# A change to a kernel

A Trainium2 kernel in raw Bass. Each change is traced through the code before it is run; then its result is given, and at the end why.

## The inputs

From the reference program:

~~~python
kernel_name = 'mk_adaln_attn_ffn_d1_seqx_r4_95f5b3'
~~~

The reference program's inputs, by name, type and shape:

~~~text
x: float32 [64, 64, 256]
condB_deltat: float32 [64]
itok_B_0_2: int32 [64]
L0_cond_amplitudes: float32 [64]
L0_cond_frequencies: float32 [64]
L0_attn_W_qkv: float32 [768, 256]
L0_attn_W_o: float32 [256, 256]
L0_attn_log_gamma: float32 [16]
L0_cond2_W1: float32 [256, 64]
L0_cond2_b1: float32 [64]
L0_cond2_v: float32 [64]
L0_ffn_clip_x: float32 [1]
L0_ffn_clip_down: float32 [1]
L0_ffn_w_gate: float32 [704, 256]
L0_ffn_w_up: float32 [704, 256]
L0_ffn_w_down: float32 [256, 704]
~~~

## The kernel

This version passes the check below. Parts that the changes do not touch are left out, as marked.

~~~python
from contextlib import ExitStack
import numpy as np
import concourse.bass as bass
from concourse import mybir
ALU = mybir.AluOpType
ACT = mybir.ActivationFunctionType
AX = mybir.AxisListType
F32 = mybir.dt.float32
F32R = mybir.dt.float32r
BF16 = mybir.dt.bfloat16
I32 = mybir.dt.int32
I8 = mybir.dt.int8
P = 128
B, S, D = 64, 64, 256
NH, DK = 16, 16
NA = 64
NI = 704
TOK = B * S
DC = D // P
HC = NH // DC
QR = HC // 2
HW = D // 2
PP = 4
TG = PP * P
G = TOK // TG
NPAIR = TOK // P
IC = -(-NI // P)
# ... lines 28 to 30 left out
NB = TOK // TB
# ... lines 32 to 40 left out
PI_2 = float(np.float32(np.floor((TWO_PI - PI_1) * 2**20) / 2**20))
PI_3 = TWO_PI - PI_1 - PI_2
# ... lines 43 to 49 stand in the diff
    cs_dram = nc.dram_tensor("cs_dram", [2, TOK], F32).ap()
    x1_dram = nc.dram_tensor("x1_dram", [D, TOK], F32).ap()
    x1_u = x1_dram.rearrange("(c p) (n t) -> n p c t", p=P, t=512)
    with ExitStack() as ctx:
        def sb(name, shape, dt=F32):
            return ctx.enter_context(nc.sbuf_tensor(name, shape, dt))
        def sem(name):
            return ctx.enter_context(nc.semaphore(name))
        psum = ctx.enter_context(nc.psum_tensor("psum", [P, 8 * 512], F32))
        bank = [psum[:, 512 * i:512 * i + 512] for i in range(8)]
# ... lines 60 to 65 left out
        vpad = carve(PP * 512).rearrange("p (n k) -> p n k", n=PP)
# ... lines 67 to 70 left out
        xres = carve(PP * D).rearrange("p (n d) -> p n d", n=PP)
        x1 = [carve(PP * D).rearrange("p (n d) -> p n d", n=PP) for _ in range(2)]
        xrot_flat = carve(DC * TG)
        xrot = xrot_flat.rearrange("p (n d) -> p n d", n=PP)
# ... lines 75 to 91 left out
        def raw(rows, cols, dt=F32):
# ... lines 93 to 95 left out
        raw_qkv, raw_o = raw(DC, 3 * D), raw(DC, D)
        raw_gu, raw_d = [raw(IC, D) for _ in range(2)], raw(DC, NI)
        gu_8, d_8 = [raw(IC, D, I8) for _ in range(2)], raw(DC, NI, I8)
# ... lines 99 to 103 left out
        decay = early[:, PP * S:PP * S + NH * S].rearrange("p (h t) -> p h t", h=NH)
        at_d = (PP + NH) * S
        d_ints = early[:, at_d:at_d + DC * NI // 2].bitcast(BF16).rearrange("p (c i) -> p c i", c=DC)
        base = early[:, at_d + DC * NI // 2:at_d + DC * NI // 2 + 5 * S].rearrange("p (k l) -> p k l", k=5)
        xin = sb("xin", [P, PP, D])
        xinT = xin[:, :, :].rearrange("p n d -> p (n d)").rearrange("p (c t) -> p c t", c=DC)
        cs_rows = sb("cs_rows", [P, 2, TG])
        cs_T = sb("cs_T", [2 * NPAIR, P])
        wT, wT_lo = sb("wT", [P, 3, DC, D], F32R), sb("wT_lo", [P, 3, DC, D], F32R)
        woT, woT_lo = sb("woT", [P, DC, D], F32R), sb("woT_lo", [P, DC, D], F32R)
# ... lines 114 to 121 stand in the diff
        dT = sb("dT", [P, IC + 1, D], BF16)
        d_col = sb("d_col", [P, DC])
        ident = sb("ident", [P, P])
        identb = sb("identb", [P, P], BF16)
# ... lines 126 to 142 stand in the diff
        base_n = sb("base_n", [P, 5])
        mean = sb("mean", [P, DC, NH])
        rs = sb("rs", [P, PP * NH])
# ... lines 146 to 148 left out
        g_inv = sb("g_inv", [P, 2, IC])
# ... lines 150 to 155 left out
        gu_ints = [early_ints[:, i * IC * D:(i + 1) * IC * D].rearrange("p (r d) -> p r d", r=IC) for i in range(2)]
        up = xin[:, :, :].rearrange("p n d -> p (n d)")
        silu_2 = silu[:, :, :].rearrange("p (s h) k -> p s (h k)", s=2)
        h_max = sb("h_max", [P, NB, V])
        h_sc = sb("h_sc", [P, 8])
        k_col = sb("k_col", [P, IC])
# ... lines 162 to 168 stand in the diff
        consts = sem("consts")
        base_ok = sem("base_ok")
        zeros = sem("zeros")
        kinds_f = sem("kinds_f")
        mask_c, masks_on = sem("mask_chain"), sem("masks_on")
        xl_ok, yl_ok, wl_ok = sem("xl_ok"), sem("yl_ok"), sem("wl_ok")
        v_rep_ok = sem("v_rep_ok")
        w_ok, wk_ok = sem("w_ok"), sem("wk_ok")
        cs_ok, cs_tr, csT_ok, cs_out, cs_in = (sem(n) for n in ("cs_ok", "cs_tr", "csT_ok", "cs_out", "cs_in"))
        ang_ok, trig_ok, pow_ok = sem("ang_ok"), sem("trig_ok"), sem("pow_ok")
        lg_abs, lg_exp, lg_one, lg_ln, lg_ok = (sem(n) for n in ("lg_abs", "lg_exp", "lg_one", "lg_ln", "lg_ok"))
        dec_arg, dec_exp, dec_ok = sem("dec_arg"), sem("dec_exp"), sem("dec_ok")
        g_sc_ok, d_sc_ok = [sem("gate_sc_ok"), sem("up_sc_ok")], sem("d_sc_ok")
        rot_c, rot_left, rot_half, rot_done = sem("rot_chain"), sem("rot_left"), sem("rot_half"), sem("rot_done")
        xT_tr, xT_ok = sem("xT_tr"), sem("xT_ok")
        k_mm, kT_ok, q_mm, q_ok, pmask_ok = (sem(n) for n in ("k_mm", "kT_ok", "q_mm", "q_ok", "pmask_ok"))
        ksq_ok, var_mm, v_mm, v_ok = (sem(n) for n in ("ksq_ok", "var_mm", "v_mm", "v_ok"))
        attn_c, cond_c = sem("attn_chain"), sem("cond_chain")
        s_mm, dec_done, y_mm, yT_ok, o_mm, x1_done = (sem(n) for n in ("s_mm", "dec_done", "y_mm", "yT_ok", "o_mm", "x1_done"))
        x1T_tr, x1T0_ok, x1T1_ok, w1_mm, tanh_ok, sv_mm = (sem(n) for n in ("x1T_tr", "x1T0_ok", "x1T1_ok", "w1_mm", "tanh_ok", "sv_mm"))
        rs_ok, tables_ok = sem("rs_ok"), sem("tables_ok")
        s_sub, ex_ok, p_ok, p_tr, pT_ok, pl_mm, pl_cp, pl_ok = (sem(n) for n in ("s_sub", "ex_ok", "p_ok", "p_tr", "pT_ok", "pl_mm", "pl_cp", "pl_ok"))
        gu_int, gu_tr, gu_ok, d_int, d_tr, dT_ok = (
            sem(n) for n in ("gu_int", "gu_tr", "gu_ok", "d_int", "d_tr", "dT_ok"))
        xm_ok, xm_all, xs_ok = sem("xm_ok"), sem("xm_all"), sem("xs_ok")
        q8_ok, xq_ok, xq0_ok, g_mm, u_mm, silu_ok = (sem(n) for n in ("q8_ok", "xq_ok", "xq0_ok", "g_mm", "u_mm", "silu_ok"))
        up_ok, h_ok, hl_ok = sem("up_ok"), sem("h_ok"), sem("hl_ok")
        hm_done, hm_ok, hm_all, hs_ok = sem("hm_done"), sem("hm_ok"), sem("hm_all"), sem("hs_ok")
# ... lines 197 to 203 stand in the diff
        K_BANK, Q_BANK, V_BANK = bank[0:2], bank[2:4], bank[0:2]
        scratch = bank[0].rearrange("q (i k) -> q i k", k=PP * NH)
        def o_bank(g, h):
            return bank[(1 if g < G - 1 else 2) + h]
        def x1T_bank(c):
            return bank[2:4] if c < G - 1 else bank[4:6]
# ... lines 210 to 237 left out
                engine.wait_ge(h_ok, own(n, v, last))
        def before(n, v, last):
# ... lines 240 to 267 stand in the diff
            def cosines(g):
                for k in range(2):
                    sp.dma_start(cs_rows[:, k, :], cs_dram[k, bass.ds(TG * g, TG)].partition_broadcast(P)).then_inc(cs_in, 16)
            def residuals(g):
                sp.wait_ge(x1_done, 2 * g)
                sp.dma_start(xres[:, :, :], x_g[g]).then_inc(xres_in, 16)
            def store_x1(c):
# ... lines 275 to 285 stand in the diff
                residuals(g)
                if g + 2 < G:
                    rows(g + 2)
                    cosines(g + 2)
                store_x1(g - 1)
            store_x1(G - 1)
            for u in range(2 * NB):
                if u == 0:
                    sp.wait_ge(x1_out, 16 * G)
                    sp.wait_ge(xq0_ok, 1)
# ... lines 296 to 306 left out
        def _(pool):
            count = [0]
            def link(ins):
                count[0] += 1
                ins.then_inc(pool_c, 1)
                pool.wait_ge(pool_c, count[0])
# ... lines 313 to 316 left out
            link(pool.affine_select(out=ident[:, :], in_=ident[:, :], compare_op=ALU.not_equal, fill=1.0, base=0,
                                    pattern=[[-1, P]], channel_multiplier=1))
            link(pool.affine_select(out=hmask[:, :], in_=hmask[:, :], compare_op=ALU.is_ge, fill=0.0, base=0,
                                    pattern=[[-DK, HC]], channel_multiplier=1))
            link(pool.affine_select(out=hmask[:, :], in_=hmask[:, :], compare_op=ALU.is_ge, fill=0.0, base=DK - 1,
                                    pattern=[[DK, HC]], channel_multiplier=-1))
            for b in range(2):
                half = slice(S * b, S * b + S)
                link(pool.iota(steps[half, :], pattern=[[1, S]], base=0, channel_multiplier=-1,
# ... lines 326 to 341 stand in the diff
                pool.tensor_tensor(rotT[:, 0, :], left, c, ALU.mult).then_inc(rot_c, 1)
                pool.tensor_tensor(rotT[:, 1, :], right, s, ALU.mult).then_inc(rot_c, 1)
                pool.wait_ge(rot_c, 4 * g - 2)
                pool.tensor_tensor(xrotT[:, 0, :], rotT[:, 0, :], rotT[:, 1, :], ALU.subtract).then_inc(rot_half, 1)
                pool.wait_ge(rot_half, g)
                pool.tensor_tensor(rotT[:, 0, :], left, s, ALU.mult).then_inc(rot_c, 1)
                pool.tensor_tensor(rotT[:, 1, :], right, c, ALU.mult).then_inc(rot_c, 1)
                pool.wait_ge(rot_c, 4 * g)
                pool.tensor_tensor(xrotT[:, 1, :], rotT[:, 0, :], rotT[:, 1, :], ALU.add).then_inc(rot_done, 1)
            def low_x(g):
                for k in range(DC):
                    pool.wait_ge(xT_ok, DC * g + k + 1)
                    pool.tensor_tensor(xT_lo[:, k, :], xrotT[:, k, :], xT[:, k, :].bitcast(F32), ALU.subtract).then_inc(xl_ok, 1)
            def allowed(c):
                def by_kind(k):
                    return kind[:, k, PP * c:PP * c + PP].unsqueeze(2).to_broadcast([P, PP, S])
                def cols(k):
# ... lines 359 to 381 stand in the diff
                                        pattern=[[-1, S]], channel_multiplier=1))
                link(pool.affine_select(out=base[half, 1, :], in_=base[half, 1, :], compare_op=ALU.is_ge, fill=0.0, base=0,
                                        pattern=[[1, S]], channel_multiplier=-1))
                link(pool.affine_select(out=base[half, 2, :], in_=base[half, 2, :], compare_op=ALU.not_equal, fill=0.0, base=0,
                                        pattern=[[1, S]], channel_multiplier=-1))
# ... lines 387 to 394 stand in the diff
                if g + 2 < G:
                    rotate(g + 2)
# ... lines 397 to 403 left out
            with pool.Fori(0, NB - 1) as n:
                multiply(n, False)
# ... lines 406 to 422 stand in the diff
                ins.then_inc(act_c, 1)
                act.wait_ge(act_c, count[0])
            def integers(raw, ints_8, ints, inv, signal):
                for r in range(raw.shape[1]):
                    ins = act.activation(ints_8[:, r, :], raw[:, r, :], ACT.Identity, scale=inv[:, r:r + 1])
                link(ins)
                act.activation(ints, ints_8, ACT.Copy).then_inc(signal, 1)
            def up_weights(c):
                act.wait_ge(gu_tr, c + 1)
                o = bank[6 + c][:, :].bitcast(BF16)
                act.activation(gT[1][:, c, :], o[:, 0:NI], ACT.Copy).then_inc(gu_ok, 1)
# ... lines 434 to 449 left out
            def q_copies(g, c):
                act.wait_ge(q_mm, DC * g + c + 1)
                for odd in range(2):
                    act.activation(qblk[:, c, odd, :], Q_BANK[c][:, :], ACT.Identity, scale=pmask[:, odd:odd + 1]).then_inc(q_ok, 1)
# ... lines 454 to 472 left out
            def exponents(c):
                act.wait_ge(s_sub, c + 1)
                act.activation(ex[:, :, :], sm[:, :, :], ACT.Exp).then_inc(ex_ok, 1)
            def pooled_rows(c):
                act.wait_ge(pl_mm, c + 1)
                for b in range(2):
# ... lines 479 to 481 left out
                    act.activation(pool_rows(pooledT, c)[:, b], pool_bank(c)[b].rearrange("q (k p j) -> q k p j", k=DC, j=S),
                                   ACT.Copy).then_inc(pl_cp, 1)
            act.wait_ge(consts, 1)
# ... lines 485 to 507 stand in the diff
                    x1_columns(c, 0)
                    x1_columns(c, 1)
# ... lines 510 to 529 left out
                    down_weights(1)
# ... lines 531 to 539 stand in the diff
            up_weights(0)
# ... lines 541 to 547 left out
            def round_rows(i, k):
                act.activation(q8[:, k, :].rearrange("p (c t) -> p c t", c=DC), pooledT[:, :, bass.ds(512 * i, 512)],
                               ACT.Identity, scale=x_sc[:, 4:5]).then_inc(q8_ok, 1)
# ... lines 551 to 584 left out
            for n in range(NB):
                for v in range(V):
# ... lines 587 to 590 left out
                    act.activation(h8_flat[:, 1024 * v:1024 * v + span(v)], hid_step(n, v), ACT.Identity,
                                   scale=k_col[:, v:v + 1]).then_inc(h8_ok, 1)
        @block.tensor
        def _(pe):
            pe.wait_ge(consts, 1)
            def parts(o, n, hi, lo, w_hi, w_lo, low_ready, signal, stationary_w):
# ... lines 597 to 603 left out
                    last = mm(w_hi, lo, k, stop=(k == n - 1))
# ... lines 605 to 613 stand in the diff
                        for r in range(QR):
                            if c == 1 and p == 0 and b == 0:
                                pe.wait_ge(dec_done, NS * g + r + 1)
                            rows = slice(32 * r, 32 * r + 32)
                            mm = pe.matmul(bank[S_BANK[r]][S * b:S * b + S, p * P:p * P + P], kT[rows, c, t:t + S], qblk[rows, c, :, t:t + S],
                                           start=True, stop=True)
                            if p == PP - 1 and b == 1:
# ... lines 621 to 627 stand in the diff
                for odd in range(2):
                    for b in range(2):
                        rows = slice(S * b, S * b + S)
                        for r in range(QR):
                            at_v = (c * QR + r) * 64 + odd * 32
# ... lines 633 to 649 left out
            def pool_tokens(c):
# ... lines 651 to 663 left out
                for b in range(2):
                    for k in range(DC):
                        for p in range(PP):
                            last = mm(k, p, b)
# ... lines 668 to 673 stand in the diff
                    last.then_inc(x1T_tr, 1)
# ... lines 675 to 681 left out
            def hidden_layer(c):
                pe.wait_ge(ld_small, SMALL)
# ... lines 684 to 698 left out
            def keep_clock(times, o, w, rows):
                for _ in range(times):
                    pe.matmul(o, w[:, :], rows, start=True, stop=True)
# ... lines 702 to 718 left out
            def project_x(g, o, s, j, signal):
                cols = slice(j * P, j * P + P)
                parts(o[j][:, :], DC, lambda k: xT[:, k, :], lambda k: xT_lo[:, k, :], lambda k: wT[:, s, k, cols],
                      lambda k: wT_lo[:, s, k, cols], lambda: pe.wait_ge(xl_ok, DC * g + DC), signal, True)
            def project_half(g, o, s, j, step, signal):
# ... lines 724 to 728 left out
                else:
                    pe.matmul(o[j][:, :], wT_lo[:, s, 1, cols], xT[:, 1, :], start=False, stop=False)
                    pe.wait_ge(xl_ok, DC * g + DC)
                    pe.matmul(o[j][:, :], wT[:, s, 0, cols], xT_lo[:, 0, :], start=False, stop=False)
                    pe.matmul(o[j][:, :], wT[:, s, 1, cols], xT_lo[:, 1, :], start=False, stop=True).then_inc(signal, 1)
            def squares(g, k, half=None):
                if half != 1:
                    pe.wait_ge(ksq_ok, DC * g + k + 1)
                    if k == 0:
                        pe.wait_ge(kT_ok, DC * g + 1)
                for p in range(PP) if half is None else range(2 * half, 2 * half + 2):
                    last = pe.matmul(scratch[:, 0, p * NH + k * HC:p * NH + k * HC + HC], ksq[:, k, p * P:p * P + P], hmask[:, :],
                                     start=True, stop=True)
# ... lines 742 to 774 stand in the diff
                if g == 0:
                    pe.wait_ge(wl_ok, 3)
# ... lines 777 to 789 left out
                if g + 1 < G:
# ... lines 791 to 802 left out
                    project_half(g + 1, K_BANK, 1, 1, 1, k_mm)
# ... lines 804 to 811 stand in the diff
                    project_half(g + 1, Q_BANK, 0, 0, 1, q_mm)
                    squares(g + 1, 0, 1)
                    values(g, 1, 1, 0)
                    project_half(g + 1, Q_BANK, 0, 1, 0, q_mm)
# ... lines 816 to 912 left out
        def _(dve):
            count = [0]
            def link(ins):
                count[0] += 1
                ins.then_inc(dve_c, 1)
                dve.wait_ge(dve_c, count[0])
            dve.memset(v_rep[:, :, :], 0.0).then_inc(dve_c, 1)
            for i in range(2):
# ... lines 921 to 942 stand in the diff
                link(dve.scalar_tensor_tensor(ang[:, 0, :], ang[:, 1, :], -part, ang[:, 0, :], ALU.mult, ALU.add))
            link(dve.tensor_scalar(ang[:, 2, :], ang[:, 0, :], 3.1415925, -3.1415925, ALU.min, ALU.max))
# ... lines 945 to 994 stand in the diff
                dve.reciprocal(inv, amax).then_inc(signal, 1)
            def gu_scales(i):
                dve.wait_ge(ld_gu[i], 16 * 3)
                scales(raw_gu[i], g_sc[:, i, :], g_inv[:, i, :], g_sc_ok[i])
# ... lines 999 to 1005 stand in the diff
                    h = c * HC + 2 * r
                    two_heads = decay[:, h:h + 2, :].rearrange("p h t -> p (h t)").unsqueeze(1).to_broadcast([P, PP, P])
                    dve.tensor_tensor(dec[:, c, r, :, :], bank[S_BANK[r]].rearrange("q (n k) -> q n k", n=PP), two_heads,
                                      ALU.mult).then_inc(dec_done, 1)
            def residual(g, h):
                dve.wait_ge(o_mm, 2 * g + h + 1)
                if h == 0:
                    dve.wait_ge(xres_in, 16 * g + 16)
                two = slice(2 * h, 2 * h + 2)
                dve.tensor_tensor(x1[g % 2][:, two, :], o_bank(g, h).rearrange("q (p d) -> q p d", p=2), xres[:, two, :],
                                  ALU.add).then_inc(x1_done, 1)
            def low_y(g, half):
                for b in range(2):
                    dve.wait_ge(yT_ok, 4 * g + 2 * half + b + 1)
                    dve.tensor_tensor(y_part(yT_lo, b, half), y_psum(b, half), y_part(yT, b, half).bitcast(F32), ALU.subtract).then_inc(yl_ok, 1)
# ... lines 1021 to 1044 left out
            def newton(g):
# ... lines 1046 to 1056 left out
                for n in range(NEWTON):
                    step(dve.tensor_tensor(t, ve, y, ALU.mult))
                    step(dve.scalar_tensor_tensor(t, t, -0.5, y, ALU.mult, ALU.mult))
                    last = dve.scalar_tensor_tensor(y, t, 1.5, y, ALU.add, ALU.mult)
                    if n < NEWTON - 1:
                        step(last)
                last.then_inc(rs_ok, 1)
# ... lines 1064 to 1070 stand in the diff
                dve.tensor_tensor(slots, rows, norm, ALU.mult).then_inc(v_ok, 1)
            def cstep(c, i, ins):
# ... lines 1073 to 1081 left out
            def softmax_weights(c):
# ... lines 1083 to 1088 left out
                dve.tensor_tensor(pn[:, :, :].rearrange("p q (b l) -> p (q b) l", l=S), ex[:, :, :],
                                  sm_c[:, 3, :].unsqueeze(2).to_broadcast([P, PP, S]), ALU.mult).then_inc(p_ok, 1)
            def largest_rows(c):
                dve.wait_ge(pl_cp, 2 * c + 2)
                dve.tensor_reduce(p_max[:, c:c + 1], pooledT[:, :, TG * c:TG * c + TG], AX.XY, ALU.max,
                                  apply_absolute_value=True).then_inc(pl_ok, 1)
            newton(0)
# ... lines 1096 to 1112 stand in the diff
                    largest_rows(c - 1)
# ... lines 1114 to 1125 stand in the diff
                residual(g, 1)
            c = G - 1
# ... lines 1128 to 1199 left out
            for n in range(1, NB):
                for v in range(V):
                    widen(n, v)
                    if v < 4:
# ... lines 1204 to 1213 stand in the diff
    from concourse import mybir as _mybir
# ... lines 1215 to 1222 stand in the diff
    args["out"] = nc.dram_tensor("out_0", (D, TOK), F32, kind="ExternalOutput").ap()
    build(nc, **args)
    r = _run(nc, [arrays], core_ids=[0])
    return _np.ascontiguousarray(_np.asarray(r.results[0]["out_0"]).T).reshape(B, S, D)
~~~

## The check

Each version is built for the chip and then run in the instruction-level simulator with its race detector on. The run must end, and the outputs must be finite and agree with the reference within bounds. A version can fail by a data race, a semaphore race, a deadlock, NaN or inf, wrong values, a read of memory that it has not written, or a refusal by the build. The simulator fills memory that was never written with NaN and refuses most reads of bytes that still belong to an earlier tile.

## Change 1, to the kernel above

~~~diff
--- before.py
+++ after.py
@@ -43,7 +43,7 @@
 ROUND = 1.5 * 2.0**23
 RSQRT_SEED = float(0x5F3759DF)
 NEWTON = 3
-def build(nc, x, x_t, deltat, kinds, amp, freq, w_qkv_t, w_o_t, log_gamma, w1, b1, v, clip_x, clip_down, w_gate, w_up, w_down, out):
+def build(nc, x, x_t, row, kinds, cols, w_qkv_t, w_o_t, w1, w_gate, w_up, w_down, out):
     x_g = x.rearrange("b s d -> (b s) d").rearrange("(g p q) d -> g q p d", p=PP, q=P)
     out_u = out.rearrange("(c p) (n t) -> n p c t", p=P, t=512)
     xt_g = x_t.rearrange("(c p) (g t) -> g p c t", p=P, t=TG)
@@ -114,8 +114,12 @@
         yT, yT_lo = sb("yT", [P, DC, TG], F32R), sb("yT_lo", [P, DC, TG], F32R)
         xT, xT_lo = sb("xT", [P, DC, TG], F32R), sb("xT_lo", [P, DC, TG], F32R)
         w1_sb = sb("w1_sb", [P, DC, NA])
-        b1_col = sb("b1_col", [P, 1])
-        v_col = sb("v_col", [P, 1])
+        cols_sb = sb("cols_sb", [P, 4])
+        f_col, a_col, b1_col, v_col = (cols_sb[:, i:i + 1] for i in range(4))
+        row_sb = sb("row_sb", [P, B + NH + 2])
+        dt_all = row_sb[:, 0:B].rearrange("p (n b) -> p n b", b=2)
+        lg_raw = row_sb[:, B:B + NH]
+        clip = row_sb[:, B + NH:B + NH + 2]
         v_rep = sb("v_rep", [P, 2, S])
         gT = [sb(f"guT{i}", [P, DC, NI], BF16) for i in range(2)]
         gT5 = [sb(f"guT5{i}", [P, DC, 2, P], BF16) for i in range(2)]
@@ -126,17 +130,13 @@
         ones = sb("ones", [P, P])
         hmask = sb("hmask", [P, HC])
         pmask = sb("pmask", [P, 2])
-        dt_all = sb("dt_all", [P, NPAIR, 2])
         dt_b = sb("dt_b", [P, NPAIR])
         kind_i = sb("kind_i", [P, NPAIR, 2], I32)
         kind = sb("kind", [P, 2, NPAIR])
-        f_col = sb("f_col", [P, 1])
-        a_col = sb("a_col", [P, 1])
         ang = sb("ang", [P, 6, NPAIR])
         a_pow = sb("a_pow", [P, NPAIR])
         cs = sb("cs", [P, 2, NPAIR])
         lg = sb("lg", [P, 5, NH])
-        clip = sb("clip", [P, 2])
         clip_s = sb("clip_s", [P, 3, 2])
         steps = sb("steps", [P, S])
         cnt = sb("cnt", [P, NPAIR])
@@ -162,7 +162,9 @@
         table = sb("table", [P, 1])
         h8 = silu[:, :, :].rearrange("p u k -> p (u k)").bitcast(I8)[:, 0:U * 512].rearrange("p (u k) -> p u k", k=512)
         h8_flat = h8.rearrange("p u k -> p (u k)")
-        ld_qkv, ld_o, ld_lg, ld_trig, ld_amp, ld_small, ld_d = sem("ld_qkv"), sem("ld_o"), sem("ld_lg"), sem("ld_trig"), sem("ld_amp"), sem("ld_small"), sem("ld_d")
+        ld_row, ld_cols, ld_q, ld_k, ld_v, ld_o, ld_small, ld_d = (
+            sem(n) for n in ("ld_row", "ld_cols", "ld_q", "ld_k", "ld_v", "ld_o", "ld_small", "ld_d"))
+        x0_in, cs1_ok, csr_tr, csr_ok = sem("x0_in"), sem("cs1_ok"), sem("csr_tr"), sem("csr_ok")
         ld_gu = [sem("ld_gate"), sem("ld_up")]
         xin_in, xres_in, x1_out = sem("xin_in"), sem("xres_in"), sem("x1_out")
         pool_c, dve_c, act_c = sem("pool_chain"), sem("dve_chain"), sem("act_chain")
@@ -197,7 +199,7 @@
         h8_ok, h80_ok, hq_ok, d_mm, dc_ok, fin_ok, out_ok = (sem(n) for n in ("h8_ok", "h80_ok", "hq_ok", "d_mm", "dc_ok", "fin_ok", "out_ok"))
         x1_in_ok = [sem(f"x1_in_ok{u}") for u in range(2 * NB)]
         block = ctx.enter_context(nc.Block())
-        TRIG, SMALL = 16 * 3, 16 * 8
+        SMALL = 16 * 2
         S_BANK = [4, 5, 6, 7]
         NS = DC * QR
         Y_BANK = [[bank[4], bank[5]], [bank[6], bank[7]]]
@@ -240,28 +242,23 @@
             return (n, v - 2, last) if v >= 2 else (n - 1, v + V - 2, False)
         @block.sync
         def _(sp):
-            sp.dma_start(lg[:, 0, :], log_gamma.partition_broadcast(P)).then_inc(ld_lg, 16)
-            sp.dma_start(dt_all[:, :, :].rearrange("p n b -> p (n b)"), deltat.partition_broadcast(P)).then_inc(ld_trig, 16)
-            for b in range(2):
-                sp.dma_start(f_col[S * b:S * b + S, :], freq.rearrange("(s o) -> s o", o=1)).then_inc(ld_trig, 16)
-            for b in range(2):
-                sp.dma_start(a_col[S * b:S * b + S, :], amp.rearrange("(s o) -> s o", o=1)).then_inc(ld_amp, 16)
-            sp.dma_start(xin[:, :, :], x_g[0]).then_inc(xin_in, 16)
-            sp.dma_start(raw_qkv, w_qkv_t.rearrange("(c p) o -> p c o", p=P)).then_inc(ld_qkv, 16)
+            sp.dma_start(row_sb[:, :], row.partition_broadcast(P)).then_inc(ld_row, 16)
+            sp.dma_start(cols_sb[:, :], cols).then_inc(ld_cols, 16)
+            w_qkv_c = w_qkv_t.rearrange("(c p) o -> p c o", p=P)
+            sp.dma_start(raw_qkv[:, :, D:2 * D], w_qkv_c[:, :, D:2 * D]).then_inc(ld_k, 16)
+            sp.dma_start(x1[1][:, :, :], x_g[0]).then_inc(x0_in, 16)
+            sp.dma_start(raw_qkv[:, :, 0:D], w_qkv_c[:, :, 0:D]).then_inc(ld_q, 16)
+            sp.dma_start(raw_qkv[:, :, 2 * D:3 * D], w_qkv_c[:, :, 2 * D:3 * D]).then_inc(ld_v, 16)
+            sp.dma_start(xinT, xt_g[1]).then_inc(xin_in, 16)
             sp.dma_start(raw_o, w_o_t.rearrange("(c p) o -> p c o", p=P)).then_inc(ld_o, 16)
-            for i, w in enumerate((w_gate, w_up)):
+            sp.dma_start(kind_i[:, :, :].rearrange("p n b -> p (n b)"), kinds.partition_broadcast(P)).then_inc(ld_small, 16)
+            sp.dma_start(w1_sb[:, :, :], w1.rearrange("(c p) a -> p c a", p=P)).then_inc(ld_small, 16)
+            sp.dma_start(xres[:, :, :], x_g[0]).then_inc(xres_in, 16)
+            for i, w in ((1, w_up), (0, w_gate)):
                 sp.dma_start(raw_gu[i][:, 0:LAST, :], w[0:LAST * P, :].rearrange("(i p) d -> p i d", p=P)).then_inc(ld_gu[i], 16)
                 for b in range(2):
                     sp.dma_start(raw_gu[i][IH * b:IH * b + IH, LAST, :], w[LAST * P:NI, :]).then_inc(ld_gu[i], 16)
             sp.dma_start(raw_d, w_down.rearrange("(c p) i -> p c i", p=P)).then_inc(ld_d, 16)
-            sp.dma_start(clip[:, 0:1], clip_x.partition_broadcast(P)).then_inc(ld_small, 16)
-            sp.dma_start(clip[:, 1:2], clip_down.partition_broadcast(P)).then_inc(ld_small, 16)
-            sp.dma_start(kind_i[:, :, :].rearrange("p n b -> p (n b)"), kinds.partition_broadcast(P)).then_inc(ld_small, 16)
-            sp.dma_start(w1_sb[:, :, :], w1.rearrange("(c p) a -> p c a", p=P)).then_inc(ld_small, 16)
-            for i in range(2):
-                sp.dma_start(b1_col[NA * i:NA * i + NA, :], b1.rearrange("(a o) -> a o", o=1)).then_inc(ld_small, 16)
-                sp.dma_start(v_col[NA * i:NA * i + NA, :], v.rearrange("(a o) -> a o", o=1)).then_inc(ld_small, 16)
-            sp.dma_start(xres[:, :, :], x_g[0]).then_inc(xres_in, 16)
             def rows(g):
                 sp.wait_ge(rot_done, g)
                 sp.dma_start(xinT, xt_g[g]).then_inc(xin_in, 16)
@@ -275,11 +272,9 @@
                 sp.wait_ge(x1T0_ok, c + 1)
                 sp.wait_ge(x1T1_ok, c + 1)
                 sp.dma_start(x1_u[c], x1T[:, :, :]).then_inc(x1_out, 16)
-            rows(1)
             sp.wait_ge(csT_ok, 1)
             sp.dma_start(cs_dram.rearrange("k (n p) -> (k n) p", p=P), cs_T[:, :]).then_inc(cs_out, 16)
             sp.wait_ge(cs_out, 16)
-            cosines(1)
             rows(2)
             cosines(2)
             for g in range(1, G):
@@ -326,16 +321,17 @@
                                allow_small_or_imprecise_dtypes=True))
             link(pool.memset(base[:, :, :], 1.0))
             pool.memset(ones[:, :], 1.0).then_inc(consts, 1)
-            pool.wait_ge(ld_amp, 16 * 2)
+            pool.wait_ge(ld_cols, 16)
             pool.wait_ge(ang_ok, 1)
-            pool.tensor_tensor(a_pow[:, 0:PP], a_col[:, 0:1].to_broadcast([P, PP]), dt_b[:, 0:PP], ALU.pow).then_inc(pow_ok, 1)
-            pool.wait_ge(lg_ok, 2)
-            pool.tensor_tensor(decay, steps[:, :].unsqueeze(1).to_broadcast([P, NH, S]),
-                               lg[:, 4, :].unsqueeze(2).to_broadcast([P, NH, S]), ALU.mult).then_inc(dec_arg, 1)
-            pool.memset(vpad, 0.0).then_inc(zeros, 1)
+            for part in (slice(0, 2 * PP), slice(2 * PP, NPAIR)):
+                n = part.stop - part.start
+                pool.tensor_tensor(a_pow[:, part], a_col.to_broadcast([P, n]), dt_b[:, part], ALU.pow).then_inc(pow_ok, 1)
             def rotate(g):
-                pool.wait_ge(xin_in, 16 * g + 16)
-                pool.wait_ge(cs_in, 2 * 16 * g)
+                pool.wait_ge(xin_in, 16 * g)
+                if g == 1:
+                    pool.wait_ge(csr_ok, 2)
+                else:
+                    pool.wait_ge(cs_in, 2 * 16 * (g - 1))
                 pool.wait_ge(rot_done, g)
                 pool.wait_ge(xl_ok, DC * g)
                 left, right, c, s = xinT[:, 0, :], xinT[:, 1, :], cs_rows[:, 0, :], cs_rows[:, 1, :]
@@ -359,23 +355,15 @@
                     return base[:, k, :].unsqueeze(1).to_broadcast([P, PP, S])
                 if c:
                     pool.wait_ge(s_sub, c)
+                else:
+                    pool.wait_ge(kinds_f, 2)
+                    pool.wait_ge(tables_ok, 2)
                 pool.tensor_tensor(mask, by_kind(0), cols(3), ALU.mult).then_inc(mask_c, 1)
                 pool.tensor_tensor(mask_t, by_kind(1), cols(4), ALU.mult).then_inc(mask_c, 1)
                 pool.wait_ge(mask_c, 3 * c + 2)
                 pool.tensor_tensor(mask, mask, mask_t, ALU.add).then_inc(mask_c, 1)
                 pool.wait_ge(mask_c, 3 * c + 3)
                 pool.tensor_tensor(mask, mask, cols(2), ALU.add).then_inc(masks_on, 1)
-            pool.wait_ge(dec_exp, 1)
-            for b in range(2):
-                half = slice(S * b, S * b + S)
-                pool.affine_select(out=decay[half, :, :], in_=decay[half, :, :], compare_op=ALU.is_ge, fill=0.0, base=0,
-                                   pattern=[[0, NH], [1, S]], channel_multiplier=-1).then_inc(dec_ok, 1)
-                pool.wait_ge(dec_ok, b + 1)
-            rest = slice(PP, NPAIR)
-            link(pool.tensor_tensor(a_pow[:, rest], a_col[:, 0:1].to_broadcast([P, NPAIR - PP]), dt_b[:, rest], ALU.pow))
-            pool.wait_ge(trig_ok, 2)
-            pool.tensor_tensor(cs[:, 0, rest], a_pow[:, rest], ang[:, 5, rest], ALU.mult).then_inc(cs_ok, 1)
-            pool.tensor_tensor(cs[:, 1, rest], a_pow[:, rest], ang[:, 4, rest], ALU.mult).then_inc(cs_ok, 1)
             for b in range(2):
                 half = slice(S * b, S * b + S)
                 link(pool.affine_select(out=base[half, 0, :], in_=base[half, 0, :], compare_op=ALU.is_ge, fill=0.0, base=0,
@@ -387,8 +375,6 @@
             pool.tensor_tensor(base[:, 3, :], base[:, 0, :], base[:, 2, :], ALU.subtract).then_inc(base_ok, 1)
             pool.tensor_tensor(base[:, 4, :], base[:, 1, :], base[:, 2, :], ALU.subtract).then_inc(base_ok, 1)
             rotate(1)
-            pool.wait_ge(kinds_f, 2)
-            pool.wait_ge(tables_ok, 2)
             for g in range(G):
                 if g + 1 < G:
                     low_x(g + 1)
@@ -406,17 +392,13 @@
             multiply(NB - 1, True)
         @block.scalar
         def _(act):
-            act.wait_ge(lg_abs, 2)
-            act.activation(lg[:, 2, :], lg[:, 1, :], ACT.Exp, scale=-1.0).then_inc(lg_exp, 1)
-            act.wait_ge(lg_one, 1)
-            act.activation(lg[:, 3, :], lg[:, 2, :], ACT.Ln).then_inc(lg_ln, 1)
             act.wait_ge(ang_ok, 2)
             act.activation(ang[:, 4, :], ang[:, 2, :], ACT.Sin).then_inc(trig_ok, 1)
             act.activation(ang[:, 5, :], ang[:, 3, :], ACT.Sin).then_inc(trig_ok, 1)
-            act.wait_ge(dec_arg, 1)
-            act.activation(decay, decay, ACT.Exp).then_inc(dec_exp, 1)
-            act.wait_ge(ld_qkv, 16)
+            act.wait_ge(ld_q, 16)
             act.activation(wT[:, 0, :, :], raw_qkv[:, :, 0:D], ACT.Copy).then_inc(w_ok, 1)
+            act.wait_ge(lg_abs, 2)
+            act.activation(lg[:, 2, :], lg[:, 1, :], ACT.Exp, scale=-1.0).then_inc(lg_exp, 1)
             count = [0]
             def link(ins):
                 count[0] += 1
@@ -485,23 +467,27 @@
             act.wait_ge(pmask_ok, 1)
             for k in range(DC):
                 act.wait_ge(xT_tr, k + 1)
-                act.activation(xT[:, k, :], bank[k][:, :], ACT.Copy).then_inc(xT_ok, 1)
+                act.activation(xT[:, k, :], bank[6 + k][:, :], ACT.Copy).then_inc(xT_ok, 1)
+                if k == 0:
+                    act.wait_ge(lg_one, 1)
+                    act.activation(lg[:, 3, :], lg[:, 2, :], ACT.Ln).then_inc(lg_ln, 1)
+            act.wait_ge(csr_tr, 1)
+            for k in range(2):
+                act.activation(cs_rows[:, k, :], bank[4 + k][:, :], ACT.Copy).then_inc(csr_ok, 1)
+            act.wait_ge(ld_v, 16)
             act.activation(wT[:, 2, :, :], raw_qkv[:, :, 2 * D:3 * D], ACT.Copy).then_inc(w_ok, 1)
             act.wait_ge(ld_o, 16)
             act.activation(woT[:, :, :], raw_o, ACT.Copy).then_inc(w_ok, 1)
-            q_copies(0, 0)
-            q_copies(0, 1)
             k_copies(0, 0)
             k_copies(0, 1)
             act.wait_ge(cs_tr, 1)
-            act.activation(cs_T[:, :], bank[2][0:2 * NPAIR, 0:P], ACT.Copy).then_inc(csT_ok, 1)
+            act.activation(cs_T[:, :], bank[4][0:2 * NPAIR, 0:P], ACT.Copy).then_inc(csT_ok, 1)
+            q_copies(0, 0)
+            act.wait_ge(dec_arg, 1)
+            act.activation(decay, decay, ACT.Exp).then_inc(dec_exp, 1)
+            q_copies(0, 1)
             for g in range(G):
                 c = g - 1
-                if g == 0:
-                    act.wait_ge(ld_small, SMALL)
-                    act.activation(clip_s[:, 0, :], clip[:, :], ACT.Exp, scale=-1.0).then_inc(lg_exp, 1)
-                    act.wait_ge(g_sc_ok[1], 1)
-                    integers(raw_gu[1], gu_8[1], gu_ints[1], g_inv[:, 1, :], gu_int)
                 if g + 1 < G and g:
                     next_x(g + 1)
                 if g:
@@ -531,9 +517,13 @@
                 if g + 1 < G:
                     q_copies(g + 1, 1)
                 if g == 0:
+                    act.wait_ge(g_sc_ok[1], 1)
+                    integers(raw_gu[1], gu_8[1], gu_ints[1], g_inv[:, 1, :], gu_int)
+                if g == 1:
+                    act.activation(clip_s[:, 0, :], clip, ACT.Exp, scale=-1.0).then_inc(lg_exp, 1)
                     act.wait_ge(d_sc_ok, 1)
                     integers(raw_d, d_8, d_ints[:, :, :], d_amax[:, 1, :], d_int)
-                if g == 1:
+                if g == 2:
                     act.wait_ge(g_sc_ok[0], 1)
                     integers(raw_gu[0], gu_8[0], gu_ints[0], g_inv[:, 0, :], gu_int)
             x1_columns(G - 1, 0)
@@ -605,9 +595,12 @@
                 if signal is not None:
                     last.then_inc(signal, 1)
             def scores(g, c):
-                if c == 0:
-                    pe.wait_ge(kT_ok, DC * g + DC)
-                    pe.wait_ge(q_ok, 2 * DC * g + 2 * DC)
+                pe.wait_ge(kT_ok, DC * g + c + 1)
+                pe.wait_ge(q_ok, 2 * DC * g + 2 * c + 2)
+                if g == 0 and c == 0:
+                    pe.wait_ge(xl_ok, DC)
+                    pe.wait_ge(csr_ok, 2)
+                    pe.wait_ge(csT_ok, 1)
                 for p in range(PP):
                     for b in range(2):
                         t = p * P + b * S
@@ -621,7 +614,10 @@
                                 mm.then_inc(s_mm, 1)
             def values(g, half, i, c):
                 if i == 0 and c == 0:
-                    pe.wait_ge(v_ok, PP * g + 2 * half + 2)
+                    pe.wait_ge(v_ok, PP * g + (2 * half + 2 if g else PP))
+                if half == 0 and i == 0:
+                    pe.wait_ge(dec_done, NS * g + QR * c + QR)
+                if c == 0 and i == 0 and half:
                     pe.wait_ge(dec_done, NS * g + NS)
                 p = 2 * half + i
                 at_y = (c * 2 + i) * S
@@ -668,6 +664,8 @@
                     last.then_inc(pl_mm, 1)
             def x1_rows(c):
                 pe.wait_ge(x1_done, 2 * c + 2)
+                if c < G - 1:
+                    pe.wait_ge(q_ok, 2 * DC * (c + 1) + 2 * DC)
                 for k in range(DC):
                     for p in range(PP):
                         last = pe.transpose(x1T_bank(c)[k][:, p * P:p * P + P], x1[c % 2][:, p, k * P:k * P + P], ident[:, :])
@@ -742,33 +740,43 @@
                 if k == DC - 1 and half != 0:
                     last.then_inc(var_mm, 1)
             def project_v(g):
-                pe.wait_ge(rs_ok, g + 1)
+                pe.wait_ge(kT_ok, DC * g + DC)
                 if g:
+                    pe.wait_ge(rs_ok, g + 1)
                     pe.wait_ge(x1_done, 2 * g - 1)
-                for j in range(2):
+                for j in (0, 1) if g else (1, 0):
+                    if g == 0 and j == 0:
+                        pe.wait_ge(rs_ok, 1)
                     for p in range(2 * j, 2 * j + 2):
                         tokens = slice(p * P, p * P + P)
                         parts(V_BANK[j][:, (p % 2) * D:(p % 2) * D + D], DC, lambda k: xT[:, k, tokens], lambda k: xT_lo[:, k, tokens],
                               lambda k: wT[:, 2, k, :], lambda k: wT_lo[:, 2, k, :], lambda: None,
                               v_mm if p % 2 else None, False)
-            keep_clock(16, bank[7][:, 0:P], ident, ident[:, :])
+            keep_clock(14, bank[3][:, 0:P], ident, ident[:, :])
+            pe.wait_ge(cs1_ok, 1)
+            for k in range(2):
+                for p in range(PP):
+                    last = pe.transpose(bank[4 + k][:, p * P:p * P + P], cs[:, k, PP + p:PP + p + 1].to_broadcast([P, P]), ident[:, :])
+            last.then_inc(csr_tr, 1)
+            keep_clock(2, bank[3][:, 0:P], ident, ident[:, :])
             for k, half in enumerate((rot_left, rot_done)):
                 pe.wait_ge(half, 1)
                 for p in range(PP):
-                    last = pe.transpose(bank[k][:, p * P:p * P + P], xrot[:, p, k * P:k * P + P], ident[:, :])
+                    last = pe.transpose(bank[6 + k][:, p * P:p * P + P], xrot[:, p, k * P:k * P + P], ident[:, :])
                 last.then_inc(xT_tr, 1)
+                keep_clock(4, bank[3][:, 0:P], ident, ident[:, :])
             pe.wait_ge(xT_ok, DC)
-            pe.wait_ge(wl_ok, 1)
-            for j in range(DC):
-                project_x(0, Q_BANK, 0, j, q_mm)
             pe.wait_ge(wk_ok, 2)
             for j in range(DC):
                 project_x(0, K_BANK, 1, j, k_mm)
             pe.wait_ge(cs_ok, 2)
-            pe.wait_ge(q_ok, 2)
-            pe.transpose(bank[2][0:2 * NPAIR, 0:P], cs[:, :, :].rearrange("p k n -> p (k n)"), ident[:, :]).then_inc(cs_tr, 1)
+            pe.wait_ge(csr_ok, 2)
+            pe.transpose(bank[4][0:2 * NPAIR, 0:P], cs[:, :, :].rearrange("p k n -> p (k n)"), ident[:, :]).then_inc(cs_tr, 1)
+            pe.wait_ge(wl_ok, 1)
+            project_x(0, Q_BANK, 0, 0, q_mm)
             squares(0, 0)
             squares(0, 1)
+            project_x(0, Q_BANK, 0, 1, q_mm)
             for g in range(G):
                 c = g - 1
                 scores(g, 0)
@@ -804,8 +812,6 @@
                     values(g, 1, 0, 0)
                     if g:
                         pe.wait_ge(s_sub, g)
-                    else:
-                        pe.wait_ge(csT_ok, 1)
                     project_half(g + 1, Q_BANK, 0, 0, 0, q_mm)
                     squares(g + 1, 0, 0)
                     values(g, 1, 0, 1)
@@ -921,22 +927,17 @@
                 dve.memset(gT5[i][:, :, :, :], 0.0).then_inc(dve_c, 1)
             dve.memset(dT[:, LAST:IC + 1, :], 0.0).then_inc(dve_c, 1)
             count[0] += 4
-            dve.wait_ge(ld_lg, 16)
-            dve.tensor_scalar(lg[:, 4, :], lg[:, 0, :], -1.0, None, ALU.mult).then_inc(lg_abs, 1)
-            dve.wait_ge(lg_abs, 1)
-            dve.tensor_tensor(lg[:, 1, :], lg[:, 4, :], lg[:, 0, :], ALU.max).then_inc(lg_abs, 1)
-            dve.wait_ge(lg_exp, 1)
-            dve.tensor_scalar(lg[:, 2, :], lg[:, 2, :], 1.0, None, ALU.add).then_inc(lg_one, 1)
-            link(dve.tensor_scalar(lg[:, 1, :], lg[:, 0, :], 0.0, None, ALU.min))
+            dve.memset(vpad, 0.0).then_inc(zeros, 1)
             dve.wait_ge(consts, 1)
             dve.tensor_scalar(steps[:, :], steps[:, :], 0.0, None, ALU.max).then_inc(lg_ok, 1)
             dve.tensor_reduce(pmask[:, :], hmask[:, :].rearrange("p (r o) -> p o r", o=2), AX.X, ALU.add).then_inc(pmask_ok, 1)
-            dve.wait_ge(ld_trig, TRIG)
+            dve.wait_ge(ld_row, 16)
             for b in range(2):
                 ins = dve.tensor_copy(dt_b[S * b:S * b + S, :], dt_all[S * b:S * b + S, :, b])
             ins.then_inc(ang_ok, 1)
             dve.wait_ge(ang_ok, 1)
-            link(dve.tensor_scalar(ang[:, 0, :], dt_b[:, :], f_col[:, 0:1], None, ALU.mult))
+            dve.wait_ge(ld_cols, 16)
+            link(dve.tensor_scalar(ang[:, 0, :], dt_b[:, :], f_col, None, ALU.mult))
             link(dve.tensor_scalar(ang[:, 1, :], ang[:, 0, :], 1.0 / TWO_PI, ROUND, ALU.mult, ALU.add))
             link(dve.tensor_scalar(ang[:, 1, :], ang[:, 1, :], -ROUND, None, ALU.add))
             for part in (PI_1, PI_2, PI_3):
@@ -945,50 +946,64 @@
             link(dve.tensor_scalar(ang[:, 3, :], ang[:, 2, :], -1.0, None, ALU.mult))
             link(dve.tensor_tensor(ang[:, 3, :], ang[:, 3, :], ang[:, 2, :], ALU.min))
             dve.tensor_scalar(ang[:, 3, :], ang[:, 3, :], np.pi / 2, None, ALU.add).then_inc(ang_ok, 1)
-            dve.wait_ge(lg_ln, 1)
-            dve.tensor_tensor(lg[:, 4, :], lg[:, 1, :], lg[:, 3, :], ALU.subtract).then_inc(lg_ok, 1)
+            dve.tensor_scalar(lg[:, 4, :], lg_raw, -1.0, None, ALU.mult).then_inc(lg_abs, 1)
+            dve.wait_ge(lg_abs, 1)
+            dve.tensor_tensor(lg[:, 1, :], lg[:, 4, :], lg_raw, ALU.max).then_inc(lg_abs, 1)
+            dve.wait_ge(ld_k, 16)
+            raw_heads = raw_qkv[:, :, D:2 * D].rearrange("p c (h d) -> p c h d", d=DK)
+            link(dve.tensor_reduce(mean[:, :, :], raw_heads, AX.X, ALU.add))
+            link(dve.tensor_scalar(mean[:, :, :], mean[:, :, :], 1.0 / DK, None, ALU.mult))
+            first, rest = slice(0, 2 * PP), slice(2 * PP, NPAIR)
             dve.wait_ge(pow_ok, 1)
             dve.wait_ge(trig_ok, 2)
-            dve.tensor_tensor(cs[:, 0, 0:PP], a_pow[:, 0:PP], ang[:, 5, 0:PP], ALU.mult)
-            link(dve.tensor_tensor(cs[:, 1, 0:PP], a_pow[:, 0:PP], ang[:, 4, 0:PP], ALU.mult))
-            dve.wait_ge(xin_in, 16)
+            dve.tensor_tensor(cs[:, 0, first], a_pow[:, first], ang[:, 5, first], ALU.mult)
+            dve.tensor_tensor(cs[:, 1, first], a_pow[:, first], ang[:, 4, first], ALU.mult).then_inc(cs1_ok, 1)
+            dve.wait_ge(cs1_ok, 1)
+            dve.wait_ge(x0_in, 16)
             cos, sin = (cs[:, i, 0:PP].unsqueeze(2).to_broadcast([P, PP, HW]) for i in range(2))
-            left, right = xin[:, :, 0:HW], xin[:, :, HW:D]
+            left, right = x1[1][:, :, 0:HW], x1[1][:, :, HW:D]
             dve.tensor_tensor(rot[:, 0, :, :], left, cos, ALU.mult)
             dve.tensor_tensor(rot[:, 1, :, :], right, sin, ALU.mult).then_inc(dve_c, 1)
             dve.tensor_tensor(x1[0][:, :, 0:HW], left, sin, ALU.mult)
             dve.wait_ge(dve_c, count[0] + 1)
             dve.tensor_tensor(xrot[:, :, 0:HW], rot[:, 0, :, :], rot[:, 1, :, :], ALU.subtract).then_inc(rot_left, 1)
             dve.tensor_tensor(x1[0][:, :, HW:D], right, cos, ALU.mult).then_inc(dve_c, 1)
+            dve.wait_ge(lg_exp, 1)
+            dve.tensor_scalar(lg[:, 2, :], lg[:, 2, :], 1.0, None, ALU.add).then_inc(lg_one, 1)
             count[0] += 2
             dve.wait_ge(dve_c, count[0])
             dve.tensor_tensor(xrot[:, :, HW:D], x1[0][:, :, 0:HW], x1[0][:, :, HW:D], ALU.add).then_inc(rot_done, 1)
+            dve.wait_ge(rot_done, 1)
+            centred = x1[0][:, 0:DC, :]
+            heads = centred.rearrange("p c (h d) -> p c h d", d=DK)
+            link(dve.tensor_tensor(heads, raw_heads, mean[:, :, :].unsqueeze(3).to_broadcast([P, DC, NH, DK]), ALU.subtract))
+            dve.tensor_copy(wT[:, 1, :, :], centred).then_inc(wk_ok, 1)
+            dve.wait_ge(wk_ok, 1)
+            dve.tensor_tensor(wT_lo[:, 1, :, :], centred, wT[:, 1, :, :].bitcast(F32), ALU.subtract).then_inc(wk_ok, 1)
+            for k in range(DC):
+                dve.wait_ge(xT_ok, k + 1)
+                dve.tensor_tensor(xT_lo[:, k, :], bank[6 + k][:, :], xT[:, k, :].bitcast(F32), ALU.subtract).then_inc(xl_ok, 1)
             def low_weights(i, w, hi, lo):
                 dve.wait_ge(w_ok, i + 1)
                 dve.tensor_tensor(lo, w, hi.bitcast(F32), ALU.subtract).then_inc(wl_ok, 1)
             low_weights(0, raw_qkv[:, :, 0:D], wT[:, 0, :, :], wT_lo[:, 0, :, :])
-            dve.wait_ge(ld_qkv, 16)
-            dve.wait_ge(rot_done, 1)
-            centred = x1[0][:, 0:DC, :]
-            raw_heads = raw_qkv[:, :, D:2 * D].rearrange("p c (h d) -> p c h d", d=DK)
-            heads = centred.rearrange("p c (h d) -> p c h d", d=DK)
-            link(dve.tensor_reduce(mean[:, :, :], raw_heads, AX.X, ALU.add))
-            link(dve.tensor_scalar(mean[:, :, :], mean[:, :, :], 1.0 / DK, None, ALU.mult))
-            for k in range(DC):
-                dve.wait_ge(xT_ok, k + 1)
-                dve.tensor_tensor(xT_lo[:, k, :], bank[k][:, :], xT[:, k, :].bitcast(F32), ALU.subtract).then_inc(xl_ok, 1)
-            link(dve.tensor_tensor(heads, raw_heads, mean[:, :, :].unsqueeze(3).to_broadcast([P, DC, NH, DK]), ALU.subtract))
-            dve.tensor_copy(wT[:, 1, :, :], centred).then_inc(wk_ok, 1)
-            dve.wait_ge(wk_ok, 1)
-            dve.tensor_tensor(wT_lo[:, 1, :, :], centred, wT[:, 1, :, :].bitcast(F32), ALU.subtract).then_inc(wk_ok, 1)
+            dve.wait_ge(pow_ok, 2)
+            dve.tensor_tensor(cs[:, 0, rest], a_pow[:, rest], ang[:, 5, rest], ALU.mult).then_inc(cs_ok, 1)
+            dve.tensor_tensor(cs[:, 1, rest], a_pow[:, rest], ang[:, 4, rest], ALU.mult).then_inc(cs_ok, 1)
+            link(dve.tensor_scalar(lg[:, 1, :], lg_raw, 0.0, None, ALU.min))
+            dve.wait_ge(lg_ln, 1)
+            dve.tensor_tensor(lg[:, 4, :], lg[:, 1, :], lg[:, 3, :], ALU.subtract).then_inc(lg_ok, 1)
+            dve.wait_ge(lg_ok, 2)
+            dve.tensor_tensor(decay, steps[:, :].unsqueeze(1).to_broadcast([P, NH, S]), lg[:, 4, :].unsqueeze(2).to_broadcast([P, NH, S]),
+                              ALU.mult).then_inc(dec_arg, 1)
+            low_weights(1, raw_qkv[:, :, 2 * D:3 * D], wT[:, 2, :, :], wT_lo[:, 2, :, :])
+            low_weights(2, raw_o, woT[:, :, :], woT_lo[:, :, :])
             def gate_weights(c):
                 dve.wait_ge(gu_tr, DC + c + 1)
                 o = bank[4 + c][:, :].bitcast(BF16)
                 dve.tensor_copy(gT[0][:, c, :], o[:, 0:NI]).then_inc(gu_ok, 1)
                 for b in range(2):
                     dve.tensor_copy(gT5[0][:, c, b, IH * b:IH * b + IH], o[:, LAST * P:NI]).then_inc(gu_ok, 1)
-            low_weights(1, raw_qkv[:, :, 2 * D:3 * D], wT[:, 2, :, :], wT_lo[:, 2, :, :])
-            low_weights(2, raw_o, woT[:, :, :], woT_lo[:, :, :])
             def scales(raw, amax, inv, signal):
                 link(dve.tensor_reduce(amax, raw, AX.X, ALU.max, apply_absolute_value=True))
                 link(dve.tensor_scalar(amax, amax, 1.0 / QMAX, None, ALU.mult))
@@ -999,7 +1014,6 @@
             def down_scales():
                 dve.wait_ge(ld_d, 16)
                 scales(raw_d, d_amax[:, 0, :], d_amax[:, 1, :], d_sc_ok)
-            gu_scales(1)
             def decays(g, c):
                 for r in range(QR):
                     dve.wait_ge(s_mm, NS * g + QR * c + r + 1)
@@ -1064,7 +1078,7 @@
                 assert done[0] == N_LINKS
             def scale_v(g, p):
                 dve.wait_ge(rs_ok, g + 1)
-                dve.wait_ge(v_mm, 2 * g + p // 2 + 1)
+                dve.wait_ge(v_mm, 2 * g + (p // 2 + 1 if g else 2 - p // 2))
                 rows = V_BANK[p // 2][:, (p % 2) * D:(p % 2) * D + D].rearrange("q (n o d) -> q n o d", o=2, d=DK)
                 slots = vpad[:, p, :].rearrange("q (n s d) -> q n s d", s=4, d=DK)[:, :, 0:4:3, :]
                 norm = rs[:, p * NH:p * NH + NH].rearrange("q (n o) -> q n o", o=2).unsqueeze(3).to_broadcast([P, NH // 2, 2, DK])
@@ -1096,17 +1110,19 @@
             for g in range(G):
                 c = g - 1
                 if g == 0:
-                    dve.wait_ge(dec_ok, 2)
+                    dve.wait_ge(base_ok, 2)
+                    dve.wait_ge(dec_exp, 1)
+                    dve.tensor_tensor(decay, decay, base[:, 1, :].unsqueeze(1).to_broadcast([P, NH, S]), ALU.mult).then_inc(dec_ok, 1)
+                    dve.wait_ge(dec_ok, 1)
                 decays(g, 0)
                 if g == 0:
                     dve.wait_ge(zeros, 1)
-                for p in range(PP):
+                for p in range(PP) if g else (2, 3, 0, 1):
                     scale_v(g, p)
                 decays(g, 1)
                 if g == 0:
                     kind_flags()
                     pooling_setup()
-                    down_scales()
                 if g:
                     softmax_scores(c)
                 if g >= 2:
@@ -1114,12 +1130,16 @@
                 if g:
                     softmax_weights(c)
                 low_y(g, 0)
-                low_y(g, 1)
-                if g == 1:
+                if g == 0:
+                    gu_scales(1)
+                elif g == 1:
+                    down_scales()
+                elif g == 2:
                     gu_scales(0)
                     dve.wait_ge(lg_exp, 2)
                     link(dve.tensor_scalar(clip_s[:, 1, :], clip_s[:, 0, :], 1.0, QMAX, ALU.add, ALU.mult))
                     link(dve.reciprocal(clip_s[:, 2, :], clip_s[:, 1, :]))
+                low_y(g, 1)
                 if g + 1 < G:
                     newton(g + 1)
                 residual(g, 0)
@@ -1204,10 +1224,10 @@
                         finish(n - 1, v)
             for i in range(4):
                 finish(NB - 1, i)
-_INS = {"x": "x", "x_t": "x", "deltat": "condB_deltat", "kinds": "itok_B_0_2", "amp": "L0_cond_amplitudes", "freq": "L0_cond_frequencies",
-        "w_qkv_t": "L0_attn_W_qkv", "w_o_t": "L0_attn_W_o", "log_gamma": "L0_attn_log_gamma", "w1": "L0_cond2_W1",
-        "b1": "L0_cond2_b1", "v": "L0_cond2_v", "clip_x": "L0_ffn_clip_x", "clip_down": "L0_ffn_clip_down",
+_INS = {"x": "x", "x_t": "x", "kinds": "itok_B_0_2", "w_qkv_t": "L0_attn_W_qkv", "w_o_t": "L0_attn_W_o", "w1": "L0_cond2_W1",
         "w_gate": "L0_ffn_w_gate", "w_up": "L0_ffn_w_up", "w_down": "L0_ffn_w_down"}
+_ROW = ("condB_deltat", "L0_attn_log_gamma", "L0_ffn_clip_x", "L0_ffn_clip_down")
+_COLS = ("L0_cond_frequencies", "L0_cond_amplitudes", "L0_cond2_b1", "L0_cond2_v")
 def kernel(**inputs):
     import numpy as _np
     import concourse.bacc as _bacc
@@ -1215,8 +1235,10 @@
     from concourse.bass_utils import run_bass_kernel_spmd as _run
     nc = _bacc.Bacc("TRN2", target_bir_lowering=False, num_devices=1)
     arrays, args = {}, {}
-    for arg, name in _INS.items():
-        a = _np.asarray(inputs[name])
+    laid = {"row": _np.concatenate([_np.asarray(inputs[n]).reshape(-1) for n in _ROW]),
+            "cols": _np.stack([_np.tile(_np.asarray(inputs[n]).reshape(-1), 2) for n in _COLS], axis=1)}
+    for arg, name in [*_INS.items(), ("row", None), ("cols", None)]:
+        a = laid[arg] if name is None else _np.asarray(inputs[name])
         a = _np.ascontiguousarray(a.reshape(-1, a.shape[-1]).T if arg.endswith("_t") else a)
         arrays[f"in_{arg}"] = a
         args[arg] = nc.dram_tensor(f"in_{arg}", a.shape, _mybir.dt.from_np(a.dtype), kind="ExternalInput").ap()
~~~

### Trace

1. Hunks in order.
   - Signature: `row` and `cols` replace seven small inputs.
   - Buffers: `cols_sb` [P,4] and `row_sb` [P,82] take over the small tiles as views.
   - Semaphores: new `ld_*`, `x0_in`, `cs1_ok`, `csr_tr`, `csr_ok`; `SMALL` = 32.
   - Sync: K, Q and V loads are split, x group 0 goes to `x1[1]`, `xinT` is loaded at once, `cosines(1)` is gone.
   - Pool: pow in two parts, the decay work leaves, `rotate` has new counts.
   - Scalar: new order, xT from banks 6 and 7, `cs_rows` from banks 4 and 5, later weight rounding.
   - Tensor: `scores`, `values`, `x1_rows` and `project_v` have new waits; the prologue is reordered.
   - Vector: decay built here, `vpad` memset here, group 0 V order 2,3,0,1, scales moved.
   - Host: the row and column arrays.

2. Host shapes. `_ROW` gives 64+16+1+1 = 82 = B+NH+2. `_COLS` tiles each 64-vector twice into [128,4], in the order f, a, b1, v, matching `f_col, a_col, b1_col, v_col`. The views agree.

3. Small loads. `ld_small` gets two DMAs, 32 = `SMALL`. Is `clip` ready for the scalar read at g=1? Scalar passed `ang_ok` 2, which Vector raises after `ld_row` and `ld_cols`. Both arrays are complete by then.

4. `xin_in`: `xt_g[1]` brings 16, `xt_g[2]` brings 32. `rotate(1)` waits for 16 and `rotate(2)` for 32. `cs_in` starts with `cosines(2)`, so `rotate(2)` waits for 32*(2-1). `rows(2)` waits for `rot_done` 2 before overwriting `xinT`, and `cosines(2)` follows it on the same queue. Consistent.

5. Cosine rows. `cs[:, k, PP+p:PP+p+1].to_broadcast([P, P])` transposed gives out[m,n] = cs[n,PP+p], the same row on every partition. Group 1 is pairs 4..7, inside `first` = 0:8. `cs1_ok` orders the read. Scalar copies banks 4 and 5 and raises `csr_ok` to 2; PE waits for 2 before using bank 4 for `cs_T`. `scores(0,0)` waits for `csT_ok`. These banks are protected.

6. xT in banks 6 and 7. Scalar reads, then Vector reads after `xT_ok`, and `scores(0,0)` waits `xl_ok` DC before writing them. The idle matmuls use bank 3, which only PE touches until Q j=1. No overlap.

7. Prologue cycle? Scalar waits `lg_one` after xT k=0. Vector raises `lg_one` before waiting for any `xT_ok`, needing `lg_exp` 1, which scalar raises before its xT part. `dec_arg` needs `lg_ln`, already issued by scalar. The V copy that raises `w_ok` to 2 precedes scalar's wait for `dec_arg`. There is no cycle in the printed lines.

8. Decay. The removed selects kept t-q >= 0. `base[half, 1, :]` is 1 there and 0 elsewhere by the same pattern. `steps` is clamped at 0, so the exponential is finite, and multiplying gives the same mask. `base_ok` 2 and `dec_exp` 1 come before the multiply, `dec_ok` 1 after it. Equivalent.

9. `vpad` memset now on Vector. Could it share bytes with `rot`? In the passing code Pool cleared `vpad` with no order against Vector's `rot` writes, so such sharing would have raced there. `x1[1]` is a separate carve; the helper for the raw buffers is left out and its layout is not judged.

10. Group 0 V order. PE does j=1, raising `v_mm` to 1, then j=0, raising it to 2. `scale_v` p=2,3 waits for 2-1=1, p=0,1 for 2. j=0 writes bank 0, the scratch, after `rs_ok` 1. j=1 writes bank 1 after `kT_ok` 2, and `squares(0,1)` has already waited `ksq_ok` 2. Counts agree.

11. `scores` now waits per c: c=0 needs `q_ok` 2, c=1 needs 4, and the same c is indexed in `kT` and `qblk`. `x1_rows` adds a full `q_ok` wait before banks 2 and 3. The call site of the output projection, which uses banks 1 and 2 in every group but the last, is left out.

12. `values`. Before: at i=0, c=0 it waited `dec_done` NS*g+NS, which is 8 for g=0. Now half 0, i=0 waits `NS * g + QR * c + QR`: 4 for c=0, 8 for c=1. Which banks are at stake? `S_BANK = [4, 5, 6, 7]` and `Y_BANK = [[bank[4], bank[5]], [bank[6], bank[7]]]`, so every Y bank is also a score bank.

13. Is `scores(g,1)` issued before `values(g,0,0,0)`? The old wait for 8 needs `decays(g,1)`, which waits `s_mm` NS*g+QR+r+1 from `scores(g,1)`. If `values` came first on PE, the passing code would hang. The omitted call lines are unchanged, so the order stands: `scores(g,1)` first.

14. Run g=0. `decays(0,0)` takes `dec_done` to 4. `scores(0,1)` waits for 1..4 and fills banks 4..7 with c=1 scores. `values(0,0,0,0)` waits `v_ok` 4 and `dec_done` 4. The second is already true. The first is raised by the four `scale_v`, which Vector issues before `decays(0,1)`. Neither says Vector has read any c=1 score. PE may write a Y bank while Vector still has to read that bank's c=1 scores.

15. Does a later wait close it? `values(0,0,0,1)` waits for 8, but the c=0 matmuls are already issued. At g=1, `v_ok` 4+2 and `dec_done` 12 leave the same gap; 16 is needed. The last group, `dec_done` 8*7+4, is the same. The `K_BANK` projections concern banks 0 and 1; an unseen `dec_done` wait at the call site cannot be excluded. The PSUM page of the Trainium skill says a TensorE write and a VectorE read of one bank and quadrant at once collide, even at other addresses, so a column argument does not save it.

16. Remaining places. `lg_exp` reaches 2 at scalar g=1, Vector waits at g=2. `g_sc_ok[1]` is raised after `low_y(0,0)`, `d_sc_ok` in g=1, `g_sc_ok[0]` in g=2, each matching scalar's iteration; the transposes' placement is left out.

17. Weighing. The prologue traces clean. The shortened `dec_done` wait leaves the PE write of a Y bank unordered with `decays(g,1)` reading that score bank, in every group from the first. The race detector is expected to report it; overwritten scores would also give wrong values, met later. Forecast: a data race on PSUM banks 4..7.

Verdict before the run: it fails with a data race (chance of passing: 14 in 100).

### Result

The version failed with a data race.

~~~text
PsumBankConflict: PSUM bank conflict (core 0): PE WRITE(psum) and the earlier DVE READ(psum) both use PSUM bank 4, partitions 0-31, and nothing orders them: the earlier instruction is DVE instruction #67 and engine PE is only synchronized with DVE instructions through #66.
Prior Instruction I-4428 : DVE TensorTensor wait:S[s_mm]>=5 out=[dt.float32@arena_set+6144:[[22528, 128], [1, 512]]] in=[dt.float32@psum_set+2048:[[4096, 128], [1, 512]], dt.float32@xq_mem_set+768:[[4096, 128], [0, 4], [1, 128]]] op=AluOpType.mult  update:S[dec_done]++1
Current Instruction I-1168 :  PE Matmult wait:S[dec_done]>=4 out=[dt.float32@psum_set+2048:[[4096, 32], [1, 64]]] in=[dt.float32@arena_set+4096:[[22528, 64], [1, 64]], dt.float32@arena_set+2048:[[22528, 64], [1, 32]]] start_tensor_calc=True stop_tensor_calc=False tile_size=(64, 32) tile_position=(0, 0) 
~~~

## Trying a fix

Steps 12 to 14 found this. PE's `dec_done` >= 4 is the new wait in `values(0, 0, 0, 0)`; DVE #67, with `s_mm` >= 5, is `decays(0, 1)` at r=0, reading bank 4. The repair must demand all NS decay reads before the first Y write.

~~~diff
--- before.py
+++ after.py
@@ -617,5 +617,5 @@
                     pe.wait_ge(v_ok, PP * g + (2 * half + 2 if g else PP))
                 if half == 0 and i == 0:
-                    pe.wait_ge(dec_done, NS * g + QR * c + QR)
+                    pe.wait_ge(dec_done, NS * g + NS)
                 if c == 0 and i == 0 and half:
                     pe.wait_ge(dec_done, NS * g + NS)
~~~

At g=0 the wait becomes 8, so all reads of banks 4 to 7 by both `decays` calls precede the first Y matmul; later groups gain the same order. The count is the original one, and the reported read with `s_mm` >= 5 shows that `scores(0, 1)` comes first, so no cycle should arise. The remaining risk is a second fault hidden by this one, in left-out lines around the moved weight rounding or shared buffers. A pass is more likely than not. Chance of passing: 77 in 100.

The patched version passed the check.

The run confirms the full `dec_done` count and shows no second fault; it was not run on a chip. This cures the fault, giving up the early start of `values` beside `decays(g, 1)`. The waits at c=1 and half 1 are now redundant. "must demand all NS decay reads before the first Y write" is too strong: the reported pair needs `dec_done` 5, and 8 is the count for all four score banks.

## Why change 1 failed

The rule goes by PSUM bank and quadrant: before PE writes into one, the other engine's earlier reads of it must be complete, whatever operands the write needs. The PSUM page of the Trainium skill says a TensorE write and a VectorE read of one bank and quadrant at once collide, and colliding reads mostly return wrong data. A late read would take Y sums as scores. The original wait at i=0, c=0 for `NS * g + NS` protected these lines.

The trace in hindsight. Steps 12 to 14 decided it and hold. Step 13 obtained the omitted call order soundly from the older wait for 8, which would hang otherwise. The failing run settles step 15's doubt about an unseen `dec_done` wait for group 0.

Two slips, without effect. Step 1 says "replace seven small inputs"; `deltat`, `amp`, `freq`, `log_gamma`, `b1`, `v`, `clip_x` and `clip_down` make eight. Step 15 says "16 is needed" at g=1; that is the count for all four score banks, and the printed lines do not show that the half 0 writes touch more than two of them, while half 1 has its own wait for 16.

Step 9 left the layout of the raw buffers unjudged, and steps 11 and 16 left call sites open; the patched version keeps all that code and passes. The gap step 15 extends to later groups follows from the count but is not named by the message.

To carry over. When a wait on a consumer's counter is split so that the first half of the work starts earlier, check the write target as well as the operands: if its PSUM bank also holds the second half's unread scores, the count must cover those reads too.
